# A change to a kernel

A Trainium2 kernel in raw Bass. Each change is traced through the code before it is run; then its result is given, and at the end why.

## The inputs

From the reference program:

~~~python
kernel_name = 'mk_early_fusion_embed_d2_tok_img1024_r4_65f18f'
~~~

The reference program's inputs, by name, type and shape:

~~~text
x: float32 [8, 256, 64, 2]
x_txt: int32 [8, 77]
L0_tok_log_dt: float32 [256]
L0_tok_inv_A_real: float32 [256, 64]
L0_tok_A_imag: float32 [256, 64]
L0_tok_B_ri: float32 [256, 64, 2]
L0_txt_E0: float32 [5000, 256]
L0_txt_W0: float32 [256, 256]
L0_txt_E1: float32 [5000, 64]
L0_txt_W1: float32 [64, 256]
L0_txt_E2: float32 [40257, 64]
L0_txt_W2: float32 [64, 256]
L0_attn_Wq: float32 [256, 256]
L0_attn_bq: float32 [256]
L0_attn_Wk: float32 [256, 256]
L0_attn_bk: float32 [256]
L0_attn_Wv: float32 [256, 256]
L0_attn_bv: float32 [256]
L0_attn_Wo: float32 [256, 256]
L0_attn_bo: float32 [256]
L0_attn_ln_g: float32 [256]
L0_attn_ln_b: float32 [256]
L0_ffn_Wg: float32 [4, 256, 4]
L0_ffn_bg: float32 [4, 4]
L0_ffn_W1: float32 [4, 256, 1024]
L0_ffn_b1: float32 [4, 1024]
L0_ffn_W2: float32 [4, 1024, 256]
L0_ffn_b2: float32 [4, 256]
L1_attn_Wq: float32 [256, 256]
L1_attn_bq: float32 [256]
L1_attn_Wk: float32 [256, 256]
L1_attn_bk: float32 [256]
L1_attn_Wv: float32 [256, 256]
L1_attn_bv: float32 [256]
L1_attn_Wg: float32 [256, 256]
L1_attn_bg: float32 [256]
L1_attn_Wo: float32 [256, 256]
L1_attn_bo: float32 [256]
L1_attn_gamma: float32 [256]
L1_attn_beta: float32 [256]
L1_ffn_router_w: float32 [16, 256]
L1_ffn_gate_up_proj: float32 [16, 256, 512]
L1_ffn_down_proj: float32 [16, 256, 256]
L1_ffn_shared_gate_w: float32 [1024, 256]
L1_ffn_shared_up_w: float32 [1024, 256]
L1_ffn_shared_down_w: float32 [256, 1024]
~~~

## The kernel

This version passes the check below. Parts that the changes do not touch are left out, as marked.

~~~python
from contextlib import ExitStack, contextmanager
import concourse.bass as bass
from concourse import mybir
F32 = mybir.dt.float32
F32R = mybir.dt.float32r
I32 = mybir.dt.int32
U32 = mybir.dt.uint32
ALU = mybir.AluOpType
ACT = mybir.ActivationFunctionType
AX = mybir.AxisListType
ds = bass.ds
B, SSM_ROWS, TXT_ROWS, D = 8, 256, 77, 256
S = SSM_ROWS + TXT_ROWS
CHUNK = S // 3
NCH = S // CHUNK
NT = B * NCH
T = B * S
# ... lines 18 to 27 left out
    def __init__(self, eng, sem, start=0):
        self.eng, self.sem, self.start, self.n = eng, sem, start, 0
# ... lines 30 to 59 left out
    def sem(name):
        sems.append(nc.alloc_semaphore(name=prefix + name))
        return sems[-1]
# ... lines 63 to 65 left out
def embed(nc, io, h, ident, ident_ready):
    with ExitStack() as ctx:
        def sb(name, shape, dt=F32):
            return ctx.enter_context(nc.sbuf_tensor(name, shape, dt))
        def sem(name):
            return ctx.enter_context(nc.semaphore(name))
# ... lines 72 to 84 left out
        loaded, params = sem("ssm_loaded"), sem("ssm_params")
# ... lines 86 to 91 left out
        NBAND = len(CUT) - 1
        col = (0, 256, 320, 384)
        KT = col[-1] // 128
        SLOTS = 4
        tokens = sb("txt_tokens", [TXT_ROWS, B], I32)
        row = sb("txt_row", [TXT_ROWS, NBAND, B], I32)
# ... lines 98 to 108 left out
        gathered = [sem(f"txt_gathered{n}") for n in range(SLOTS)]
# ... lines 110 to 123 left out
        def _(sp):
            sp.dma_start(tokens[:], io["x_txt"]).then_inc(t_loaded, 16)
            for half in range(2):
                rows = slice(64 * half, 64 * half + 64)
                sp.dma_start(par[rows, 0, :], io["log_dt"].rearrange("(o h) -> o h", o=1).broadcast_to([64, D])).then_inc(params, 16)
                sp.dma_start(par[rows, 1, :], io["inv_A_real"]).then_inc(params, 16)
                sp.dma_start(par[rows, 2, :], io["A_imag"]).then_inc(params, 16)
                sp.dma_start(par[rows, 3, :], io["B_ri"][0]).then_inc(params, 16)
                sp.dma_start(par[rows, 4, :], io["B_ri"][1]).then_inc(params, 16)
            sp.dma_start(sign[:], io["sign"]).then_inc(params, 16)
            sp.dma_start(ssm_x[:, 0], io["x"].rearrange("r n c h -> (r n) c h")).then_inc(loaded, 16)
            sp.dma_start(ssm_x[0:64, 1], io["x"][1]).then_inc(loaded, 16)
            sp.dma_start(ssm_x[64:128, 1], io["x"][0]).then_inc(loaded, 16)
            sp.dma_start(ident[:], io["ident"]).then_inc(ident_ready, 16)
# ... lines 138 to 162 left out
        def _(v):
            c = Chain(v, dve)
            v.sem_inc(stored, 2)
# ... lines 166 to 250 left out
            v.wait_ge(loaded, 48)
# ... lines 252 to 265 left out
            for a in range(1, NA):
                wr = w_hi[:, 0, a:a + 1, :].broadcast_to([128, B, D])
                if a == 1:
                    v.sem_inc(left_done, 1)
# ... lines 270 to 283 left out
        def _(pe):
            pe.sem_inc(multiplied, 2)
            pe.wait_ge(ident_ready, 16)
# ... lines 287 to 323 left out
        def _(g):
            def gather(b):
                for k in range(NBAND):
                    g.indirect_dma_start(
                        emb[:, b % SLOTS, col[k]:col[k + 1]], None, io[f"E{k}"],
                        bass.IndirectOffsetOnAxis(ap=row[:, k, b:b + 1].bitcast(U32), axis=0)).then_inc(gathered[b % SLOTS], 16)
# ... lines 330 to 332 left out
            for b in range(B):
                g.wait_ge(gathered[b % SLOTS], (b // SLOTS + 1) * NBAND * 16)
# ... lines 335 to 378 left out
def normalise(nc, name, src, dst_t, ident, ident_ready, known_stats=None):
    with ExitStack() as ctx:
        def sb(what, shape, dt=F32):
            return ctx.enter_context(nc.sbuf_tensor(f"{name}_{what}", shape, dt))
        def sem(what):
            return ctx.enter_context(nc.semaphore(f"{name}_{what}"))
        U = 4
# ... lines 386 to 388 left out
        rows = sb("rows", [CHUNK, U, D])
        ps = ctx.enter_context(nc.psum_tensor(f"{name}_ps", [128, U, 512], F32))
# ... lines 391 to 411 left out
        def _(act):
            act.wait_ge(var_ready, 1)
            nc.scalar.sqrt(small[:, 1, :], small[:, 0, :]).then_inc(root_done, 1)
            act.sem_inc(copied, U)
# ... lines 416 to 422 left out
        def _(pe):
            pe.wait_ge(ident_ready, 16)
            pe.sem_inc(turned, U)
# ... lines 426 to 434 left out
def linear_attention(nc, io, h, h_stats, x_t, to_zero, ident, ident_ready):
    with ExitStack() as ctx:
        def sb(name, shape, dt=F32):
            return ctx.enter_context(nc.sbuf_tensor("la_" + name, shape, dt))
        sem = ctx.enter_context(cleared_semaphores(nc, "la_"))
# ... lines 440 to 463 left out
        loaded, dve, x_copied, projected = sem("loaded"), sem("dve"), sem("x_copied"), sem("projected")
        qv_ok, k_mult, k_ok, k_max_ok = sem("qv_ok"), sem("k_mult"), sem("k_ok"), sem("k_max_ok")
        q_sub, q_exp, k_exp_ok, k_turned = sem("q_sub"), sem("q_exp"), sem("k_exp_ok"), sem("k_turned")
        k_rows_ok, q_rows_ok, q_turned, q_t_ok = sem("k_rows_ok"), sem("q_rows_ok"), sem("q_turned"), sem("q_t_ok")
        state_mult, state_ok, out_mult, out_ok = sem("state_mult"), sem("state_ok"), sem("out_mult"), sem("out_ok")
        var_ready, root_done, n_ok, n_turned = sem("var_ready"), sem("root_done"), sem("n_ok"), sem("n_turned")
# ... lines 470 to 476 stand in the diff
        NQ = 3
        TQ = NT // NQ
        def heads(ap):
            return ap.rearrange("p t (g e) -> p t g e", e=DH)
# ... lines 481 to 483 left out
        def _(sp):
            sp.dma_start(w_qv[:], io["la_w_qv"]).then_inc(loaded, 16)
            sp.dma_start(w_k[:], io["la_w_k"]).then_inc(loaded, 16)
            sp.dma_start(w_o[:], io["la_w_o"]).then_inc(loaded, 16)
            sp.dma_start(b_qv[:], io["la_b_qv"].broadcast_to([CHUNK, 2 * D])).then_inc(loaded, 16)
            sp.dma_start(b_o[:], io["la_b_o"].broadcast_to([CHUNK, D])).then_inc(loaded, 16)
            sp.dma_start(cols[:], io["la_cols"]).then_inc(loaded, 16)
            sp.dma_start(head_mask[:], io["head_mask"]).then_inc(loaded, 16)
# ... lines 492 to 498 stand in the diff
            g.memset(zeros[:], 0.0).then_inc(zero_ok, 1)
            with g.Fori(0, NT // 2) as i:
                for p in range(2):
                    t = i * 2 + p
                    g.wait_ge(projected, t + 1)
                    g.tensor_copy(x_s[:, p], x_t[:, :, ds(t * CHUNK, CHUNK)]).then_inc(x_copied, 1)
            g.wait_ge(loaded, 16 * 7)
            g.tensor_tensor(h[:], h[:], b_o[:].unsqueeze(1).broadcast_to([CHUNK, NT, D]), ALU.add).then_inc(bias_added, 1)
        @block.tensor
        def _(pe):
            for s in (projected, k_turned, state_mult, q_turned, out_mult, n_turned, o_mult):
                pe.sem_inc(s, 2)
            pe.wait_ge(loaded, 16 * 7)
            pe.wait_ge(ident_ready, 16)
# ... lines 513 to 575 left out
            def project_pair(i):
                for p in range(2):
                    t = i * 2 + p
                    pe.wait_ge(n_t_ok, t + 3)
                    pe.wait_ge(h_ok, t + 1)
# ... lines 581 to 590 left out
        def _(act):
            for s in (k_ok, q_t_ok, out_ok, n_t_ok):
                act.sem_inc(s, 2)
            act.wait_ge(loaded, 16 * 7)
# ... lines 595 to 597 left out
            with act.Fori(0, B) as b:
                for m in range(KC):
                    act.wait_ge(k_mult, b * KC + m + 1)
                    nc.scalar.activation(k_t[:, m, ds(b, 1), :].rearrange("p o s -> p (o s)"), ps[:, 2 + m, 0:S],
                                         ACT.Identity, bias=cols[:, 0, m:m + 1]).then_inc(k_ok, 1)
# ... lines 603 to 638 left out
        def _(v):
            c = Chain(v, dve)
            for s, n in ((qv_ok, 4), (k_rows_ok, 2), (state_ok, 2), (h_ok, 2)):
                v.sem_inc(s, n)
            v.wait_ge(loaded, 16 * 7)
# ... lines 644 to 709 left out
            def add_pair(i):
                for p in range(2):
                    t = i * 2 + p
                    v.wait_ge(o_mult, t + 3)
                    row = h[:, ds(t, 1), :].rearrange("p o d -> p (o d)")
                    v.tensor_tensor(row, row, ps[0:CHUNK, 2 + p, 0:D], ALU.add).then_inc(h_ok, 1)
            def stats_pair(i):
                for p in range(2):
                    t = i * 2 + p
                    v.wait_ge(h_ok, t + 3)
# ... lines 720 to 728 left out
EXPERTS, ROUNDS, FF = 4, 4, 1024
FT = FF // 128
NG2 = 2
GT = NT // NG2
WIN = 128
NW = (2 * GT * CHUNK + EXPERTS * (WIN - 1)) // WIN
# ... lines 735 to 737 left out
TW = 444
NP = T // TW // 2
TC = TW // CHUNK
def wait_if(eng, sem, count):
    if not isinstance(count, int) or count >= 1:
        eng.wait_ge(sem, count)
def recursive_mixture(nc, io, h, h_stats, x_sorted, y_sorted, h_dram, ident):
    with ExitStack() as ctx:
        def sb(name, shape, dt=F32):
            return ctx.enter_context(nc.sbuf_tensor("mo_" + name, shape, dt))
        sem = ctx.enter_context(cleared_semaphores(nc, "mo_"))
        PHASES = NG2 * ROUNDS
        GU = 2
        RING = 2 * GU
# ... lines 752 to 764 left out
        y_rows = sb("y_rows", [CHUNK, RING, 2, D])
# ... lines 766 to 768 left out
        before = sb("before", [CHUNK, 2, EXPERTS, EXPERTS])
        early = sb("early", [CHUNK, CHUNK])
        ones = sb("ones", [CHUNK, CHUNK])
        numbers = sb("numbers", [CHUNK, NW])
        fills = sb("fills", [CHUNK, MOST])
        keep = sb("keep", [CHUNK, EXPERTS * GT])
# ... lines 775 to 781 left out
        place = sb("place", [CHUNK, NG2, 2, GT], I32)
# ... lines 783 to 790 left out
        ps = ctx.enter_context(nc.psum_tensor("mo_ps", [128, 8, 512], F32))
        HID, TURN, XT, Y, GA, GL = 0, 2, 4, 5, 6, 7
        loaded, w_loaded, h_stored = sem("loaded"), [sem(f"w_loaded{n}") for n in range(4)], [sem("h_stored0"), sem("h_stored1")]
        ones_ok, dve, var_ready, root_done = sem("ones_ok"), sem("dve"), sem("var_ready"), sem("root_done")
        kept_loaded, w_hi_ok, w_lo_ok = [sem("kept_loaded0"), sem("kept_loaded1")], sem("w_hi_ok"), sem("w_lo_ok")
        half_added, row_ok, gate_turned, x_f_ok, gate_mult = (sem("half_added"), sem("row_ok"), sem("gate_turned"),
# ... lines 797 to 800 left out
        pool_step, weigh_dve, weight_ok = sem("pool_step"), sem("weigh_dve"), sem("weight_ok")
        scattered, rows_there, gathered = sem("scattered"), sem("rows_there"), [sem(f"gathered{j}") for j in range(RING)]
        x_loaded = [sem("x_loaded0"), sem("x_loaded1")]
        y_stored = [sem("y_stored0"), sem("y_stored1")]
        x_turned, x_hi_ok, x_lo_ok, hid_mult = sem("x_turned"), sem("x_hi_ok"), sem("x_lo_ok"), sem("hid_mult")
        biased, gelu_ok, g_turned = sem("biased"), sem("gelu_ok"), sem("g_turned")
        hi_ok, lo_ok, y_mult, y_ok = sem("hi_ok"), sem("lo_ok"), sem("y_mult"), sem("y_ok")
# ... lines 808 to 832 left out
        def _(sp):
            for dst, name in ((w_g, "mo_w_g"), (b_g, "mo_b_g"), (before, "before"), (early, "early"), (numbers, "mo_numbers"),
# ... lines 835 to 838 left out
                sp.dma_start(dst[:], src).then_inc(loaded, 16)
            for grp in range(NG2):
                part = slice(grp * GT, (grp + 1) * GT)
                sp.dma_start(h_dram[:, part, :], h[:, part, :]).then_inc(h_stored[grp], 16)
# ... lines 843 to 846 left out
            def load(s, q, grp, w):
                sp.wait_ge(x_turned, q + 1)
                sp.dma_start(x[:, s, :], window(x_sorted, grp, w)).then_inc(x_loaded[s], 16)
            def store(s, q, grp, w):
                sp.wait_ge(y_ok, q + 3)
                sp.dma_start(window(y_sorted, grp, w), y[:, s, :]).then_inc(y_stored[s], 16)
            def phase(ph, grp, rnd):
                for w in range(NW):
# ... lines 855 to 857 left out
                    elif not is_last(ph):
                        if w + 2 == NW:
                            sp.wait_ge(scattered, (ph + 2) * 16 * 2 * GT)
                            sp.sem_inc(rows_there, 1)
# ... lines 862 to 866 left out
            sp.wait_ge(scattered, 16 * 2 * GT)
# ... lines 868 to 874 left out
        def _(gp):
            def arrived(*waits):
                for s, n in waits:
                    gp.wait_ge(s, n)
                gp.sem_inc(pool_step, 1)
            def scatter(ex, grp):
                arrived((place_ok, ex + 1), (row_ok, ex * GT + GT))
                for t in range(GT):
                    for k in range(2):
                        gp.indirect_dma_start(x_sorted[grp], bass.IndirectOffsetOnAxis(ap=place[:, grp, k, t:t + 1].bitcast(U32), axis=0),
                                              row_of(grp, t), None).then_inc(scattered, 16)
# ... lines 886 to 1066 left out
        def _(v):
# ... lines 1068 to 1132 left out
            def set_places(ex, grp):
# ... lines 1134 to 1164 left out
                to = win_expert[:, slot_of(grp, 0):slot_of(grp, NW)]
# ... lines 1166 to 1177 left out
                v.tensor_copy(place[:, grp], place_f[:]).then_inc(place_ok, 1)
# ... lines 1179 to 1206 left out
            def keep_y(s, q, e, stores):
                v.wait_ge(y_mult, q * 2 + 4)
                wait_if(v, y_stored[s], stores * 16)
                v.tensor_tensor(y[:, s, :], ps[:, Y, 256 * s:256 * s + D], b2[:, ds(e, 1), :].rearrange("p o d -> p (o d)"),
                                ALU.add).then_inc(y_ok, 1)
# ... lines 1212 to 1257 left out
            part = h[:, 0:GT, :]
            v.wait_ge(row_ok, (PHASES + 1) * GT)
            v.wait_ge(kept_loaded[0], 16)
            v.tensor_tensor(part, part, kept(0), ALU.add).then_inc(kept_added, 1)
            v.wait_ge(kept_added, 1)
            for t in range(GT):
                v.bn_stats(h_stats[:, t, :], h[:, t, :]).then_inc(stats_ok, 1)
            v.wait_ge(kept_loaded[1], 16)
            for b in range(GB):
# ... lines 1267 to 1271 left out
                for t in ts:
                    v.wait_ge(half_added, PHASES * GT - GT + t + 1)
                    v.scalar_tensor_tensor(h[:, GT + t, :], last_rows[:, t, 1, :], weight[:, 1, 1, t:t + 1],
                                           last_rows[:, t, 0, :], ALU.mult, ALU.add).then_inc(row_ok, 1)
                part = slice(b * GU, (b + 1) * GU)
                v.wait_ge(row_ok, (PHASES + 1) * GT + (b + 1) * GU)
                v.tensor_tensor(h[:, GT:NT, :][:, part, :], h[:, GT:NT, :][:, part, :], kept(1)[:, part, :], ALU.add).then_inc(kept_added, 1)
                v.wait_ge(kept_added, b + 2)
                for t in ts:
                    v.bn_stats(h_stats[:, GT + t, :], h[:, GT + t, :]).then_inc(stats_ok, 1)
def retention(nc, io, h, x_t, ident):
    with ExitStack() as ctx:
        def sb(name, shape, dt=F32):
            return ctx.enter_context(nc.sbuf_tensor("re_" + name, shape, dt))
        def sem(name):
            return ctx.enter_context(nc.semaphore("re_" + name))
        U = 2 * NCH
# ... lines 1289 to 1310 left out
        rows = sb("rows", [CHUNK, 2, D])
        ps = ctx.enter_context(nc.psum_tensor("re_ps", [128, 8, 512], F32))
        QK, VG, TURN, SC, OUT, ST = 0, 1, 2, 3, 5, 7
        loaded, dve, x_copied, projected = sem("loaded"), sem("dve"), sem("x_copied"), sem("projected")
# ... lines 1315 to 1317 left out
        pool_step, stats_ok, n_ok, r_ok, n_turned, n_t_ok, o_mult, h_ok = sem("pool_step"), sem("stats_ok"), sem("n_ok"), sem("r_ok"), sem("n_turned"), sem("n_t_ok"), sem("o_mult"), sem("h_ok")
        block = ctx.enter_context(nc.Block())
        @block.sync
        def _(sp):
            sp.dma_start(w[:], io["re_w"]).then_inc(loaded, 16)
            sp.dma_start(w_o[:], io["re_w_o"]).then_inc(loaded, 16)
            sp.dma_start(bias[:], io["re_bias"].broadcast_to([CHUNK, 4 * D])).then_inc(loaded, 16)
            sp.dma_start(rows3[:], io["re_rows3"].broadcast_to([CHUNK, 3, D])).then_inc(loaded, 16)
            sp.dma_start(decay[:], io["decay"]).then_inc(loaded, 16)
            sp.dma_start(causal[:], io["causal"]).then_inc(loaded, 16)
            sp.dma_start(head_mask[:], io["head_mask"]).then_inc(loaded, 16)
            sp.dma_start(head_of[:], io["head_of"]).then_inc(loaded, 16)
# ... lines 1330 to 1346 left out
        def _(g):
            g.wait_ge(loaded, LOADED)
            def take_x(t, u):
                g.wait_ge(projected, t + 1)
                g.tensor_copy(x_s[:, u % 2], x_t[:, :, ds(t * CHUNK, CHUNK)]).then_inc(x_copied, 1)
            def gates(t):
                g.wait_ge(gates_ready, t + 1)
                g.wait_ge(out_mult, t + 3)
                g.sem_inc(pool_step, 1)
                v_at, g_at, row = one(vg, t)[:, 0:D], one(vg, t)[:, D:2 * D], one(h, t)
                g.tensor_tensor(v_at, g_at, rows3[:, 2, :], ALU.mult).then_inc(gate_ok, 1)
                g.tensor_tensor(row, row, rows3[:, 0, :], ALU.add).then_inc(gate_ok, 1)
                g.wait_ge(gate_ok, t * 3 + 1)
                g.sem_inc(pool_step, 1)
# ... lines 1361 to 1379 left out
        def _(pe):
            for s, n in ((projected, 2), (sc_mult, 2 * NG), (out_mult, 2), (n_turned, 2), (o_mult, 2)):
                pe.sem_inc(s, n)
            pe.wait_ge(loaded, LOADED)
# ... lines 1384 to 1446 left out
            def project_pair(i):
                for p in range(2):
                    t = i * 2 + p
                    pe.wait_ge(n_t_ok, t + 3)
                    pe.wait_ge(h_ok, t + 1)
# ... lines 1452 to 1461 left out
        def _(act):
            for s, n in ((qk_t_ok, 1), (out_ok, 2), (n_t_ok, 2)):
                act.sem_inc(s, n)
# ... lines 1465 to 1487 left out
        def _(v):
            for s, n in ((qkvg_ok, 1), (sc_ok, 2), (h_ok, 2)):
                v.sem_inc(s, n)
            c = Chain(v, dve)
            v.wait_ge(loaded, LOADED)
# ... lines 1493 to 1504 left out
            def mask_scores(t, u):
                v.wait_ge(out_mult, t + 2)
                if u % NCH > 0:
                    v.tensor_tensor(state[:], ps[:, ST, 0:D].rearrange("p (m e) -> p m e", m=KC),
                                    head_mask[:].unsqueeze(1).broadcast_to([128, KC, 128]), ALU.mult).then_inc(st_ok, 1)
                for n in range(NG):
                    v.wait_ge(sc_mult, t * NG + n + 1 + 2 * NG)
                    v.tensor_tensor(sc[:, GH * n:GH * n + GH, :],
                                    ps[0:CHUNK, SC + n % 2, 0:GH * CHUNK].rearrange("p (g i) -> p g i", g=GH),
                                    causal[:].unsqueeze(1).broadcast_to([CHUNK, GH, CHUNK]), ALU.mult).then_inc(sc_ok, 1)
# ... lines 1515 to 1536 left out
            def rows_pair(i):
# ... lines 1538 to 1542 left out
                for p in range(2):
                    v.wait_ge(r_ok, i * 4 + p + 1)
                    v.tensor_tensor(rows[:, p, :], rows[:, p, :], one(vg, i * 2 + p)[:, D:2 * D], ALU.mult).then_inc(r_ok, 1)
                for p in range(2):
                    v.wait_ge(r_ok, i * 4 + p + 3)
                    v.tensor_tensor(rows[:, p, :], rows[:, p, :], one(vg, i * 2 + p)[:, 0:D], ALU.add).then_inc(n_ok, 1)
            def add_pair(i):
                for p in range(2):
                    t = i * 2 + p
                    v.wait_ge(o_mult, t + 3)
                    row = h[:, ds(t, 1), :].rearrange("p o d -> p (o d)")
                    v.tensor_tensor(row, row, ps[0:CHUNK, 2 + p, 0:D], ALU.add).then_inc(h_ok, 1)
            rows_pair(0)
            with v.Fori(0, NT // 2 - 1) as i:
                rows_pair(i + 1)
                add_pair(i)
            add_pair(NT // 2 - 1)
NEXP, EF, SF = 16, 256, 1024
ST = SF // 128
# ... lines 1562 to 1568 stand in the diff
        def sem(name):
            return ctx.enter_context(nc.semaphore("sh_" + name))
        w_hi, w_lo = sb("w_hi", [128, SHW], F32R), sb("w_lo", [128, SHW], F32R)
# ... lines 1572 to 1578 stand in the diff
        lg = sb("lg", [CHUNK, NT, NEXP])
        hot = sb("hot", [CHUNK, NT, NEXP])
        early = sb("early", [CHUNK, CHUNK])
        ones = sb("ones", [CHUNK, CHUNK])
        numbers = sb("numbers", [CHUNK, NEXP + G_TILES])
        keep = sb("keep", [CHUNK, NEXP * NT])
        ends = sb("ends", [CHUNK, 4, NEXP])
        ends_i = sb("ends_i", [CHUNK, NEXP], I32)
# ... lines 1587 to 1590 left out
        rows = sb("rows", [CHUNK, 2, D])
        y_f = big[:, 4 * TW:6 * TW].rearrange("p (m t) -> p m t", m=KC)
        ps = ctx.enter_context(nc.psum_tensor("sh_ps", [128, 8, 512], F32))
        GATE, UP, Y, XT = 0, 2, 4, 6
        loaded, gu_loaded, lo_ok_w, hi_ok_w = (sem("loaded"), sem("gu_loaded"),
                                                                sem("lo_ok_w"), sem("hi_ok_w"))
        staged = [sem("staged0"), sem("staged1")]
        dve, var_ready, root_done, rows_ok, r_turned, r_t_ok = (sem("dve"), sem("var_ready"), sem("root_done"), sem("rows_ok"),
# ... lines 1599 to 1605 stand in the diff
        block = ctx.enter_context(nc.Block())
        WH = SHW // 2
        raw = w_gu[:].rearrange("p e k f -> p (e k f)")[:, 0:SHW]
        Y_FREE = ST + 1
        w1 = [w[:, 0:ST * 2 * KC * 128].rearrange("p (f u k c) -> p f u k c", f=ST, u=2, k=KC) for w in (w_hi, w_lo)]
# ... lines 1611 to 1613 left out
        def all_tiles(eng, tile):
            tile(0, 0)
            with eng.Fori(0, NP - 1) as i:
                tile(i * 2 + 1, 1)
                tile(i * 2 + 2, 0)
# ... lines 1619 to 1625 stand in the diff
                sp.dma_start(raw[:, WH * n:WH * n + WH], io["sh_w"][:, WH * n:WH * n + WH]).then_inc(staged[n], 16)
            sp.wait_ge(lo_ok_w, 2)
            sp.dma_start(w_gu[:], io["ex_gu"]).then_inc(gu_loaded, 16)
            sp.wait_ge(gu_loaded, 16)
        @block.gpsimd
        def _(gp):
            for n in range(2):
                at = slice(WH * n, WH * n + WH)
# ... lines 1634 to 1649 stand in the diff
                    pe.wait_ge(rows_ok, t + 1)
                    pe.wait_ge(r_t_ok, t + 1)
                    for k in range(KC):
                        mm = pe.transpose(ps[:, p, k * CHUNK:(k + 1) * CHUNK], rows[:, p, 128 * k:128 * k + 128],
                                          ident[0:CHUNK, 0:CHUNK])
                    mm.then_inc(r_turned, 1)
            def logits_pair(i):
                for p in range(2):
# ... lines 1658 to 1660 left out
                    for k in range(KC):
                        mm = pe.matmul(ps[0:CHUNK, 2 + p, 0:NEXP], x_f[:, p, k * CHUNK:(k + 1) * CHUNK], router[:, k, :],
# ... lines 1663 to 1673 left out
            pe.wait_ge(scale_ok, 2)
            pe.wait_ge(lo_ok_w, 2)
            def back(j):
                pe.wait_ge(y_f_ok, j + 2)
                pe.wait_ge(h_ok, j + 1)
                pe.wait_ge(x_f_ok, (2 * NP if is_at(j, 2 * NP - 1) else j + 2) * TC + 2)
# ... lines 1680 to 1684 left out
            def turn(j, c):
                pe.wait_ge(rows2_ok, j * TC + c + 1)
                pe.wait_ge(x_f_ok, j * TC + c + 1)
                wait_if(pe, h_ok, j)
# ... lines 1689 to 1692 left out
            def tile(j, p):
                pe.wait_ge(x_lo_ok, j + 2)
                for k in range(ST + 2):
                    if k < ST:
                        q = j * ST + k
                        pe.wait_ge(prod_ok, q + 1)
# ... lines 1699 to 1706 left out
                    if k >= 2:
# ... lines 1708 to 1713 left out
                        mm.then_inc(y_mult, 1)
# ... lines 1715 to 1723 left out
        def _(act):
            for s, n in ((r_t_ok, 2), (x_f_ok, 2), (y_f_ok, 1)):
                act.sem_inc(s, n)
# ... lines 1727 to 1731 left out
            with act.Fori(0, NT // 2) as i:
                for p in range(2):
                    t = i * 2 + p
                    act.wait_ge(r_turned, t + 3)
                    act.wait_ge(lg_mult, t + 1)
                    nc.scalar.copy(x_f[:, p, 0:KC * CHUNK], ps[:, p, 0:KC * CHUNK]).then_inc(r_t_ok, 1)
# ... lines 1738 to 1744 stand in the diff
                act.wait_ge(hid_mult, q + 1)
                nc.scalar.activation(g[:, k % 2, :], ps[:, GATE + k % 2, 0:TW], ACT.Silu).then_inc(silu_ok, 1)
                act.wait_ge(prod_ok, q + 3)
                act.wait_ge(y_mult, q + ST)
                nc.scalar.copy(g_hi[:, k % 2, :], pr[:, k % 2, :]).then_inc(hi_ok, 1)
            def keep_x(j, c):
                act.wait_ge(x_lo_ok, j + 1)
                act.wait_ge(turned, j * TC + c + 3)
                nc.scalar.copy(x_f[:, :, c * CHUNK:(c + 1) * CHUNK],
                               ps[:, XT + c % 2, 0:KC * CHUNK].rearrange("p (k t) -> p k t", k=KC)).then_inc(x_f_ok, 1)
            def part_x(j, p):
                act.wait_ge(x_f_ok, j * TC + TC + 2)
                act.wait_ge(y_mult, j * ST + 1)
                nc.scalar.copy(x_hi[:, p], x_f[:]).then_inc(x_hi_ok, 1)
            def tile(j, p):
# ... lines 1760 to 1768 left out
                act.wait_ge(y_mult, j * ST + ST + Y_FREE)
                act.wait_ge(back_turned, j + 1)
                nc.scalar.copy(y_f[:], ps[:, Y:Y + KC, 0:TW]).then_inc(y_f_ok, 1)
# ... lines 1772 to 1774 left out
            act.wait_ge(scale_ok, 2)
            all_tiles(act, tile)
        @block.vector
        def _(v):
            for s, n in ((lg_ok, 2), (x_lo_ok, 1), (prod_ok, 2), (lo_ok, 2), (h_ok, 1)):
                v.sem_inc(s, n)
# ... lines 1781 to 1786 left out
            def row_tile(t, slot):
                return v.tensor_scalar(rows[:, slot, :], h[:, ds(t, 1), :].rearrange("p o d -> p (o d)"),
# ... lines 1789 to 1796 left out
                    v.tensor_copy(lg[:, ds(i * 2 + p, 1), :].rearrange("p o e -> p (o e)"),
                                  ps[0:CHUNK, 2 + p, 0:NEXP]).then_inc(lg_ok, 1)
            rows_pair(0)
            with v.Fori(0, NT // 2 - 1) as i:
                rows_pair(i + 1)
# ... lines 1802 to 1808 stand in the diff
            v.wait_ge(score_arg, 1)
            number = numbers[:, 0:NEXP].unsqueeze(1).broadcast_to(by_e)
            c.step(v.tensor_tensor(hot[:], lg[:], small[:, 3, :].unsqueeze(2).broadcast_to(by_e), ALU.is_ge))
            c.wait()
            c.step(v.tensor_tensor(lg[:], hot[:], number, ALU.mult))
# ... lines 1814 to 1816 left out
            v.tensor_tensor(hot[:], number, small[:, 5, :].unsqueeze(2).broadcast_to(by_e), ALU.is_equal).then_inc(hot_ok, 1)
# ... lines 1818 to 1851 left out
            v.tensor_copy(place[:], small[:, 3, :]).then_inc(scale_ok, 1)
# ... lines 1853 to 1861 left out
            v.scalar_tensor_tensor(small[:, 5, :], mv[:, :, 0], -1.0, small[:, 4, :], ALU.mult, ALU.mult).then_inc(scale_ok, 1)
            def place_row(j, c):
                v.wait_ge(turned, j * TC + c + 1)
                row_tile(j * TC + c, c % 2).then_inc(rows2_ok, 1)
# ... lines 1866 to 1868 left out
            def add_back(j):
                v.wait_ge(back_turned, j + 2)
                v.wait_ge(x_rows_ok, NT)
                out = h[:, ds(j * TC, TC), :].rearrange("p (a b) d -> p a (b d)", a=2)
                v.tensor_tensor(out, out, ps[0:CHUNK, XT:XT + 2, :], ALU.add).then_inc(h_ok, 1)
            def tile(j, p):
                for k in range(ST + 1):
                    if k < ST:
# ... lines 1877 to 1879 left out
                        v.tensor_tensor(pr[:, k % 2, :], g[:, k % 2, :], ps[:, UP + k % 2, 0:TW], ALU.mult).then_inc(prod_ok, 1)
                    if k >= 1:
                        q = j * ST + k - 1
                        v.wait_ge(hi_ok, q + 1)
                        v.wait_ge(y_mult, q + ST)
# ... lines 1885 to 1888 left out
                    if 2 <= k < 2 + TC and not is_at(j, 2 * NP - 1):
                        place_row(j + 1, k - 2)
                    if k == 3 + TC and not is_at(j, 2 * NP - 1):
                        rest_x(j + 1, 1 - p)
            for c in range(TC):
                place_row(0, c)
# ... lines 1895 to 1901 stand in the diff
        def sem(name):
# ... lines 1903 to 1926 stand in the diff
        def all_tiles(eng, body):
            for u in range(U):
                body(0, u)
            with eng.Fori(1, G_TILES // U - 1) as i:
                for u in range(U):
                    body(i, u)
            for u in range(U):
# ... lines 1934 to 1961 stand in the diff
                pe.sem_inc(s, n)
            def expert(q):
                return pe.value_load(tile_expert[0:1, ds(q, 1)], min_val=0, max_val=NEXP - 1)
            def turn_x(q, u, loads):
                pe.wait_ge(x_loaded[u % XS], loads * 16)
                pe.wait_ge(x_t_ok, q + 1)
                for k in range(KC):
                    mm = pe.transpose(ps[:, XT + u % 2, ROWS * k:ROWS * k + ROWS], x[:, u % XS, 128 * k:128 * k + 128], ident[:])
                mm.then_inc(x_turned, 1)
            def gate_up(q, u, e):
                pe.wait_ge(x_t_ok, q + 3)
                pe.wait_ge(prod_ok, q + 1)
                for k in range(KC):
                    mm = pe.matmul(ps[0:ROWS, GU + u % 2, :], x_t[:, u % 2, k, :],
                                   w_gu[:, ds(e, 1), k, :].rearrange("p o f -> p (o f)"), start=(k == 0), stop=(k == KC - 1))
                mm.then_inc(gu_mult, 1)
            def turn_prod(q, u):
                pe.wait_ge(prod_ok, q + 3)
                pe.wait_ge(p_t_ok, q + 1)
                for k in range(EF // 128):
                    mm = pe.transpose(ps[:, PT + u % 2, ROWS * k:ROWS * k + ROWS], pr[:, u % 2, 128 * k:128 * k + 128], ident[:])
                mm.then_inc(p_turned, 1)
            def down(q, u, e):
                pe.wait_ge(p_t_ok, q + 3)
                pe.wait_ge(y_ok, q + 1)
# ... lines 1987 to 1989 left out
                mm.then_inc(y_mult, 1)
# ... lines 1991 to 2013 left out
        def _(act):
            for s, n in ((x_t_ok, 2), (p_t_ok, 2)):
                act.sem_inc(s, n)
            def keep_x(q, u):
                act.wait_ge(x_turned, q + 1 + XS)
                act.wait_ge(gu_mult, q + 1)
                nc.scalar.copy(x_t[:, u % 2].rearrange("p k t -> p (k t)"), ps[:, XT + u % 2, 0:KC * ROWS]).then_inc(x_t_ok, 1)
            def keep_prod(q, u):
                act.wait_ge(p_turned, q + 3)
                act.wait_ge(y_mult, q + 1)
                nc.scalar.copy(pr_t[:, u % 2].rearrange("p k t -> p (k t)"), ps[:, PT + u % 2, 0:EF]).then_inc(p_t_ok, 1)
            def body(i, u):
# ... lines 2026 to 2029 left out
                act.wait_ge(prod_ok, q + 1)
                nc.scalar.activation(g[:, u % 2, :], ps[0:ROWS, GU + u % 2, 0:EF], ACT.Silu).then_inc(silu_ok, 1)
                if not is_at(q, G_TILES - 1):
                    keep_x(q + 1, u + 1)
            keep_x(0, 0)
            all_tiles(act, body)
            keep_prod(G_TILES - 1, U - 1)
        @block.vector
# ... lines 2038 to 2059 stand in the diff
        h_stats = ctx.enter_context(nc.sbuf_tensor("h_stats", [CHUNK, NT, 6], F32))
        ident = ctx.enter_context(nc.sbuf_tensor("ident", [128, 128], F32))
# ... lines 2062 to 2073 stand in the diff
            normalise(nc, "n2", h, x_t, ident, ident_ready, h_stats)
            retention(nc, io, h, x_t, ident)
# ... lines 2076 to 2083 stand in the diff
    def pairs(w):
        return w.reshape(w.shape[0] // 128, 128, -1).transpose(1, 0, 2)
    io = {
        "x": f("x").transpose(3, 2, 0, 1), "log_dt": f("L0_tok_log_dt"), "inv_A_real": f("L0_tok_inv_A_real").T,
        "A_imag": f("L0_tok_A_imag").T, "B_ri": f("L0_tok_B_ri").transpose(2, 1, 0),
        "sign": np.repeat(np.array([[1.0], [-1.0]], np.float32), MODES, axis=0),
        "x_txt": f("x_txt").T, "W_txt": np.concatenate([f("L0_txt_W0"), f("L0_txt_W1"), f("L0_txt_W2")]).reshape(3, 128, D).transpose(1, 0, 2),
        "E0": f("L0_txt_E0"), "E1": f("L0_txt_E1"), "E2": f("L0_txt_E2"),
        "la_w_qv": pairs(np.concatenate([f("L0_attn_Wq").T, f("L0_attn_Wv").T], axis=1)),
        "la_w_k": pairs(f("L0_attn_Wk").T), "la_w_o": pairs(f("L0_attn_Wo").T),
        "la_b_qv": np.concatenate([f("L0_attn_bq"), f("L0_attn_bv")])[None], "la_b_o": f("L0_attn_bo")[None],
        "la_cols": np.stack([f("L0_attn_bk"), f("L0_attn_ln_g"), f("L0_attn_ln_b")]).reshape(3, KC, 128).transpose(2, 0, 1),
        "head_mask": np.kron(np.eye(8, dtype=np.float32), np.ones((16, 16), np.float32)),
        "mo_w": np.concatenate([
# ... lines 2098 to 2102 left out
        "mo_keep": (np.arange(EXPERTS * GT) % GT != 0).astype(np.float32)[None],
        "before": np.stack([np.tri(EXPERTS, k=-1), np.tri(EXPERTS, k=-1).T]).astype(np.float32)[None],
        "re_w": pairs(np.concatenate([f("L1_attn_W" + n) for n in "qkvg"], axis=1)), "re_w_o": pairs(f("L1_attn_Wo")),
        "re_bias": np.concatenate([f("L1_attn_b" + n) for n in "qkvg"])[None],
        "re_rows3": np.stack([f("L1_attn_bo"), f("L1_attn_gamma"), f("L1_attn_beta")])[None],
        "decay": np.stack([0.25 * 0.99 ** np.arange(S), 0.99 ** -np.arange(S).astype(np.float64)], axis=1)
        .astype(np.float32).reshape(NCH, CHUNK, 2).transpose(1, 0, 2),
        "causal": np.tri(CHUNK, dtype=np.float32).T, "head_of": np.kron(np.eye(8, dtype=np.float32), np.ones((16, 1), np.float32)),
        "router": pairs(f("L1_ffn_router_w").T), "early": np.tri(CHUNK, k=-1, dtype=np.float32).T,
        "keep": (np.arange(NEXP * NT) % NT != 0).astype(np.float32)[None],
        "numbers": np.concatenate([np.arange(NEXP) - NEXP, np.arange(G_TILES)]).astype(np.float32)[None],
        "sh_w": np.concatenate([
            np.stack([f("L1_ffn_shared_gate_w"), f("L1_ffn_shared_up_w")]).reshape(2, ST, 128, KC, 128)
            .transpose(4, 1, 0, 3, 2).reshape(128, -1),
# ... lines 2117 to 2122 stand in the diff
def kernel(**inputs):
    import concourse.bacc as _bacc
    from concourse.bass_utils import run_bass_kernel_spmd as _run
    nc = _bacc.Bacc("TRN2", target_bir_lowering=False, num_devices=1)
    arrays, io = {}, {}
    for name, a in host_arrays(inputs).items():
        arrays[f"in_{name}_dram"] = a
        io[name] = nc.dram_tensor(f"in_{name}_dram", a.shape, mybir.dt.from_np(a.dtype), kind="ExternalInput").ap()
    out = nc.dram_tensor("out_0_dram", (B, S, D), F32, kind="ExternalOutput").ap()
# ... lines 2132 to 2134 left out
~~~

## The check

Each version is built for the chip and then run in the instruction-level simulator with its race detector on. The run must end, and the outputs must be finite and agree with the reference within bounds. A version can fail by a data race, a semaphore race, a deadlock, NaN or inf, wrong values, a read of memory that it has not written, or a refusal by the build. The simulator fills memory that was never written with NaN and refuses most reads of bytes that still belong to an earlier tile. The race detector takes semaphore waits and drains, with what follows from them, as order. Queue order serves between TensorE's matmuls and transposes, except in the row-tile case below; on another engine it does not order a compute instruction's write after an earlier compute instruction's read, whatever the distance. It also counts as data races, when nothing orders them, two engines on one PSUM bank and 32-partition quadrant, reads included; two matmuls from different row tiles of one tiling mode into one bank and quadrant; and two Pool instructions in which different Q7 cores both read or both write the same 16 partitions, the cores being counted from each operand's start partition. A wait on an engine's compute instruction covers its earlier compute instructions. Most reads of SBUF or PSUM bytes last written under another tensor's name are refused, padding included.

## Change 1, to the kernel above

~~~diff
--- before.py
+++ after.py
@@ -470,7 +470,7 @@
         n_t_ok, o_mult, h_ok, bias_added = sem("n_t_ok"), sem("o_mult"), sem("h_ok"), sem("bias_added")
         k_inv_ok, zero_ok, zeroed = sem("k_inv_ok"), sem("zero_ok"), sem("zeroed")
         k_red, stats_ok = sem("k_red"), sem("stats_ok")
-        zeros = sb("zeros", [128, D])
+        zeros = sb("zeros", [128, D + 1])
         ps = ctx.enter_context(nc.psum_tensor("la_ps", [128, 8, 512], F32))
         block = ctx.enter_context(nc.Block())
         QV_BANKS = (0, 1, 4, 5)
@@ -492,7 +492,7 @@
             sp.wait_ge(zero_ok, 1)
             for ap in to_zero:
                 sp.dma_start(ap.rearrange("(p n) d -> p n d", p=128),
-                             zeros[:].unsqueeze(1).broadcast_to([128, ap.shape[0] // 128, D])).then_inc(zeroed, 16)
+                             zeros[:, 0:ap.shape[1]].unsqueeze(1).broadcast_to([128, ap.shape[0] // 128, ap.shape[1]])).then_inc(zeroed, 16)
             sp.wait_ge(zeroed, 16 * len(to_zero))
         @block.gpsimd
         def _(g):
@@ -1562,7 +1562,10 @@
 ROWS = 128
 G_TILES = (T + NEXP * (ROWS - 1)) // ROWS
 SHW = ST * (2 * KC * 128 + D)
-def route_and_share(nc, io, h, x_sorted, place, tile_expert, w_gu, ident):
+FAR = 4096
+def scatter_row(nc, rows, to, place, t):
+    return nc.gpsimd.indirect_dma_start(to, bass.IndirectOffsetOnAxis(ap=place[:, t:t + 1].bitcast(U32), axis=0), rows[:, t, :], None)
+def route_and_share(nc, io, h, x_sorted, h_sorted, h_scattered, place, tile_expert, w_gu, ident):
     with ExitStack() as ctx:
         def sb(name, shape, dt=F32):
             return ctx.enter_context(nc.sbuf_tensor("sh_" + name, shape, dt))
@@ -1572,7 +1575,8 @@
         stats = sb("stats", [CHUNK, NT, 6])
         mv = sb("mv", [CHUNK, NT, 2])
         small = sb("small", [CHUNK, 6, NT])
-        x_rows = sb("x_rows", [CHUNK, NT, D])
+        x_rows = sb("x_rows", [CHUNK, NT, D + 1])
+        ids = sb("ids", [CHUNK, NT])
         x_f = sb("x_f", [128, KC, TW])
         x_hi, x_lo = sb("x_hi", [128, 2, KC, TW], F32R), sb("x_lo", [128, 2, KC, TW], F32R)
         router = sb("router", [128, KC, NEXP])
@@ -1599,7 +1603,8 @@
                                                                 sem("r_turned"), sem("r_t_ok"))
         lg_mult, lg_ok, hot_ok, counted, score_arg, score_ok = (sem("lg_mult"), sem("lg_ok"), sem("hot_ok"), sem("counted"),
                                                                 sem("score_arg"), sem("score_ok"))
-        scale_ok, x_rows_ok, scattered = sem("scale_ok"), sem("x_rows_ok"), sem("scattered")
+        scale_ok, x_rows_ok, scattered, ids_ok, pool_step = (sem("scale_ok"), sem("x_rows_ok"), sem("scattered"), sem("ids_ok"),
+                                                             sem("pool_step"))
         rows2_ok, turned, x_f_ok, x_hi_ok, x_lo_ok = sem("rows2_ok"), sem("turned"), sem("x_f_ok"), sem("x_hi_ok"), sem("x_lo_ok")
         hid_mult, silu_ok, prod_ok, hi_ok, lo_ok = sem("hid_mult"), sem("silu_ok"), sem("prod_ok"), sem("hi_ok"), sem("lo_ok")
         y_mult, y_f_ok, back_turned, h_ok = sem("y_mult"), sem("y_f_ok"), sem("back_turned"), sem("h_ok")
@@ -1619,7 +1624,7 @@
             tile(2 * NP - 1, 1)
         @block.sync
         def _(sp):
-            for dst, name in ((router, "router"), (early, "early"), (keep, "keep"), (numbers, "numbers")):
+            for dst, name in ((router, "router"), (early, "early"), (keep, "keep"), (numbers, "numbers"), (ids, "ids")):
                 src = io[name]
                 sp.dma_start(dst[:], src if src.shape[0] > 1 else src.broadcast_to([CHUNK, src.shape[1]])).then_inc(loaded, 16)
             for n in range(2):
@@ -1634,16 +1639,23 @@
                 gp.wait_ge(hi_ok_w, n + 1)
                 gp.tensor_tensor(w_lo[:, at], raw[:, at], w_hi[:, at].bitcast(F32), ALU.subtract).then_inc(lo_ok_w, 1)
             gp.wait_ge(scale_ok, 2)
+            gp.wait_ge(ids_ok, 1)
+            gp.sem_inc(pool_step, 1)
             for t in range(NT):
                 gp.wait_ge(x_rows_ok, t + 1)
                 gp.indirect_dma_start(x_sorted, bass.IndirectOffsetOnAxis(ap=place[:, t:t + 1].bitcast(U32), axis=0),
                                       x_rows[:, t, :], None).then_inc(scattered, 16)
+            for j in range(2 * NP - 1):
+                gp.wait_ge(h_ok, j + 2)
+                gp.sem_inc(pool_step, 1)
+                for t in range(j * TC, (j + 1) * TC):
+                    scatter_row(nc, h, h_sorted, place, t).then_inc(h_scattered, 16)
             gp.wait_ge(scattered, 16 * NT)
         @block.tensor
         def _(pe):
             for s, n in ((r_turned, 2), (lg_mult, 2), (turned, 2), (y_mult, Y_FREE), (back_turned, 1)):
                 pe.sem_inc(s, n)
-            pe.wait_ge(loaded, 16 * 4)
+            pe.wait_ge(loaded, 16 * 5)
             def turn_pair(i):
                 for p in range(2):
                     t = i * 2 + p
@@ -1738,7 +1750,7 @@
             act.wait_ge(score_arg, 1)
             nc.scalar.activation(small[:, 4, :], small[:, 3, :], ACT.Sigmoid).then_inc(score_ok, 1)
             def scaled_rows(t):
-                nc.scalar.activation(x_rows[:, t, :], h[:, t, :], ACT.Identity,
+                nc.scalar.activation(x_rows[:, t, 0:D], h[:, t, :], ACT.Identity,
                                      bias=small[:, 5, t:t + 1], scale=small[:, 4, t:t + 1]).then_inc(x_rows_ok, 1)
             def silu(j, k):
                 q = j * ST + k
@@ -1802,7 +1814,8 @@
                 keep_logits(i)
             keep_logits(NT // 2 - 1)
             v.wait_ge(lg_ok, NT + 2)
-            v.wait_ge(loaded, 16 * 4)
+            v.wait_ge(loaded, 16 * 5)
+            v.tensor_copy(x_rows[:, :, D], ids[:]).then_inc(ids_ok, 1)
             by_e = [CHUNK, NT, NEXP]
             tables = big[0:CHUNK, 0:4 * NT * NEXP].rearrange("p (a n) -> p a n", a=4)
             v.tensor_reduce(small[:, 3, :], lg[:], AX.X, ALU.max).then_inc(score_arg, 1)
@@ -1895,7 +1908,7 @@
             rest_x(0, 0)
             all_tiles(v, tile)
             add_back(2 * NP - 1)
-def routed_experts(nc, io, h, out, x_sorted, y_sorted, place, tile_expert, w_gu, ident):
+def routed_experts(nc, io, h, out, x_sorted, h_sorted, h_scattered, place, tile_expert, w_gu, ident):
     with ExitStack() as ctx:
         def sb(name, shape, dt=F32):
             return ctx.enter_context(nc.sbuf_tensor("ex_" + name, shape, dt))
@@ -1903,24 +1916,21 @@
             return ctx.enter_context(nc.semaphore("ex_" + name))
         U = 6
         XS = 3
-        NGATHER = 6
-        TG = NT // NGATHER
         w_d = sb("w_d", [128, NEXP, EF // 128, D])
-        x = sb("x", [ROWS, XS, D])
+        x = sb("x", [ROWS, XS, D + 1])
+        h_rows = sb("h_rows", [ROWS, XS, D])
+        row = sb("row", [ROWS, G_TILES], I32)
         x_t = sb("x_t", [128, 2, KC, ROWS])
         g = sb("g", [ROWS, 2, EF])
         pr = sb("pr", [ROWS, 2, EF])
         pr_t = sb("pr_t", [128, 2, EF // 128, ROWS])
         y = sb("y", [ROWS, G_TILES, D])
-        y_rows = sb("y_rows", [CHUNK, NT, D])
         ps = ctx.enter_context(nc.psum_tensor("ex_ps", [128, 8, 512], F32))
         XT, GU, PT, Y = 0, 2, 4, 6
         w_loaded, x_turned, x_t_ok, gu_mult, silu_ok = sem("w_loaded"), sem("x_turned"), sem("x_t_ok"), sem("gu_mult"), sem("silu_ok")
-        x_loaded = [sem(f"x_loaded{u}") for u in range(XS)]
-        prod_ok, p_turned, p_t_ok, y_mult, y_ok, y_stored = (sem("prod_ok"), sem("p_turned"), sem("p_t_ok"), sem("y_mult"),
-                                                             sem("y_ok"), sem("y_stored"))
-        gathered = [sem(f"gathered{n}") for n in range(NGATHER)]
-        h_ok, out_stored = sem("h_ok"), sem("out_stored")
+        x_loaded, h_loaded = [sem(f"x_loaded{u}") for u in range(XS)], [sem(f"h_loaded{u}") for u in range(XS)]
+        prod_ok, p_turned, p_t_ok, y_mult, y_ok = sem("prod_ok"), sem("p_turned"), sem("p_t_ok"), sem("y_mult"), sem("y_ok")
+        row_ok, pool_step, out_stored = sem("row_ok"), sem("pool_step"), sem("out_stored")
         block = ctx.enter_context(nc.Block())
         def is_at(q, n):
             return isinstance(q, int) and q == n
@@ -1934,28 +1944,33 @@
                 body(G_TILES // U - 1, u)
         @block.sync
         def _(sp):
-            with sp.Fori(0, G_TILES // U) as i:
-                for u in range(U):
-                    q = i * U + u
-                    sp.wait_ge(x_turned, q + 1)
-                    sp.dma_start(x[:, u % XS, :], x_sorted[ds(q * ROWS, ROWS), :]).then_inc(x_loaded[u % XS], 16)
-            for n in range(NGATHER):
-                sp.wait_ge(h_ok, n + 1)
-                sp.dma_start(out.rearrange("c (j p) d -> p (c j) d", p=CHUNK)[:, TG * n:TG * n + TG, :],
-                             h[:, TG * n:TG * n + TG, :]).then_inc(out_stored, 16)
-            sp.wait_ge(out_stored, 16 * NGATHER)
+            def load(q):
+                wait_if(sp, x_turned, XS + q - XS + 1)
+                wait_if(sp, row_ok, q - XS + 1)
+                sp.dma_start(x[:, q % XS, :], x_sorted[q * ROWS:q * ROWS + ROWS, :]).then_inc(x_loaded[q % XS], 16)
+            def load_h(q):
+                wait_if(sp, y_ok, q - XS + 1 + 2 if q >= XS else 0)
+                sp.dma_start(h_rows[:, q % XS, :], h_sorted[q * ROWS:q * ROWS + ROWS, :]).then_inc(h_loaded[q % XS], 16)
+            for q in range(XS):
+                load(q)
+            sp.wait_ge(h_scattered, 16 * NT)
+            for q in range(XS):
+                load_h(q)
+            for q in range(XS, G_TILES):
+                load(q)
+                load_h(q)
         @block.gpsimd
         def _(gp):
             gp.dma_start(w_d[:], io["ex_d"]).then_inc(w_loaded, 16)
-            with gp.Fori(0, G_TILES // U) as i:
-                for u in range(U):
-                    q = i * U + u
-                    gp.wait_ge(y_ok, q + 3)
-                    gp.dma_start(y_sorted[ds(q * ROWS, ROWS), :], y[:, ds(q, 1), :].rearrange("p o d -> p (o d)")).then_inc(y_stored, 16)
-            gp.wait_ge(y_stored, 16 * G_TILES)
-            for t in range(NT):
-                gp.indirect_dma_start(y_rows[:, t, :], None, y_sorted,
-                                      bass.IndirectOffsetOnAxis(ap=place[:, t:t + 1].bitcast(U32), axis=0)).then_inc(gathered[t // TG], 16)
+            for t in range(NT - TC, NT):
+                scatter_row(nc, h, h_sorted, place, t).then_inc(h_scattered, 16)
+            to = out.rearrange("c s d -> (c s) d")
+            for q in range(G_TILES):
+                gp.wait_ge(y_ok, q + 3)
+                gp.sem_inc(pool_step, 1)
+                gp.indirect_dma_start(to, bass.IndirectOffsetOnAxis(ap=row[:, q:q + 1].bitcast(U32), axis=0), y[:, q, :], None,
+                                      bounds_check=T - 1, oob_is_err=False).then_inc(out_stored, 16)
+            gp.wait_ge(out_stored, 16 * G_TILES)
         @block.tensor
         def _(pe):
             for s, n in ((x_turned, XS), (gu_mult, 2), (p_turned, 2), (y_mult, 2)):
@@ -2038,22 +2053,24 @@
         def _(v):
             for s, n in ((prod_ok, 2), (y_ok, 2)):
                 v.sem_inc(s, n)
-            def keep_y(q, u):
+            def keep_row(q, i, u):
+                v.wait_ge(x_loaded[u % XS], (i * (U // XS) + u // XS + 1) * 16)
+                v.tensor_scalar(row[:, ds(q, 1)], x[:, u % XS, D:D + 1], float(FAR), None, ALU.add).then_inc(row_ok, 1)
+            def keep_y(q, i, u):
                 v.wait_ge(y_mult, q + 3)
-                v.tensor_copy(y[:, ds(q, 1), :].rearrange("p o d -> p (o d)"), ps[0:ROWS, Y + u % 2, 0:D]).then_inc(y_ok, 1)
+                v.wait_ge(h_loaded[u % XS], (i * (U // XS) + u // XS + 1) * 16)
+                v.tensor_tensor(y[:, ds(q, 1), :].rearrange("p o d -> p (o d)"), ps[0:ROWS, Y + u % 2, 0:D], h_rows[:, u % XS, :],
+                                ALU.add).then_inc(y_ok, 1)
             def body(i, u):
                 q = i * U + u
+                keep_row(q, i, u)
                 v.wait_ge(silu_ok, q + 1)
                 v.wait_ge(p_turned, q + 1)
                 v.tensor_tensor(pr[:, u % 2, :], g[:, u % 2, :], ps[0:ROWS, GU + u % 2, EF:2 * EF], ALU.mult).then_inc(prod_ok, 1)
                 if not is_at(q, 0):
-                    keep_y(q - 1, u - 1)
+                    keep_y(q - 1, i if u else i - 1, (u - 1) % U)
             all_tiles(v, body)
-            keep_y(G_TILES - 1, U - 1)
-            for n in range(NGATHER):
-                v.wait_ge(gathered[n], 16 * TG)
-                part = h[:, TG * n:TG * n + TG, :]
-                v.tensor_tensor(part, part, y_rows[:, TG * n:TG * n + TG, :], ALU.add).then_inc(h_ok, 1)
+            keep_y(G_TILES - 1, G_TILES // U - 1, U - 1)
 def build(nc, io, out):
     with ExitStack() as ctx:
         h = ctx.enter_context(nc.sbuf_tensor("h", [CHUNK, NT, D], F32))
@@ -2062,12 +2079,12 @@
         ident_ready = ctx.enter_context(nc.semaphore("ident_ready"))
         mx_sorted, my_sorted = ([nc.dram_tensor(f"m{n}_sorted{grp}", (SORTED, D), F32, kind="Internal").ap()
                                  for grp in range(NG2)] for n in "xy")
-        x_sorted = nc.dram_tensor("x_sorted", (G_TILES * ROWS, D), F32, kind="Internal").ap()
-        y_sorted = nc.dram_tensor("y_sorted", (G_TILES * ROWS, D), F32, kind="Internal").ap()
+        x_sorted = nc.dram_tensor("x_sorted", (G_TILES * ROWS, D + 1), F32, kind="Internal").ap()
+        h_sorted = nc.dram_tensor("h_sorted", (G_TILES * ROWS, D), F32, kind="Internal").ap()
         embed(nc, io, h, ident, ident_ready)
         with nc.sbuf_tensor("x0_t", [128, KC, T], F32) as x_t:
             normalise(nc, "n0", h, x_t, ident, ident_ready)
-            linear_attention(nc, io, h, h_stats, x_t, mx_sorted + [x_sorted], ident, ident_ready)
+            linear_attention(nc, io, h, h_stats, x_t, mx_sorted + [x_sorted, h_sorted], ident, ident_ready)
         h_dram = nc.dram_tensor("h_rows", (CHUNK, NT, D), F32, kind="Internal").ap()
         recursive_mixture(nc, io, h, h_stats, mx_sorted, my_sorted, h_dram, ident)
         with nc.sbuf_tensor("x2_t", [128, KC, T], F32) as x_t:
@@ -2076,8 +2093,9 @@
         place = ctx.enter_context(nc.sbuf_tensor("place", [CHUNK, NT], I32))
         tile_expert = ctx.enter_context(nc.sbuf_tensor("tile_expert", [CHUNK, G_TILES], I32))
         w_gu = ctx.enter_context(nc.sbuf_tensor("ex_w_gu", [128, NEXP, KC, 2 * EF], F32))
-        route_and_share(nc, io, h, x_sorted, place, tile_expert, w_gu, ident)
-        routed_experts(nc, io, h, out, x_sorted, y_sorted, place, tile_expert, w_gu, ident)
+        h_scattered = ctx.enter_context(nc.semaphore("h_scattered"))
+        route_and_share(nc, io, h, x_sorted, h_sorted, h_scattered, place, tile_expert, w_gu, ident)
+        routed_experts(nc, io, h, out, x_sorted, h_sorted, h_scattered, place, tile_expert, w_gu, ident)
 def host_arrays(inputs):
     import numpy as np
     f = lambda n: np.asarray(inputs[n])
@@ -2117,6 +2135,7 @@
             f("L1_ffn_shared_down_w").T.reshape(ST, 128, D).transpose(1, 0, 2).reshape(128, -1)], axis=1),
         "ex_gu": f("L1_ffn_gate_up_proj").reshape(NEXP, KC, 128, 2 * EF).transpose(2, 0, 1, 3),
         "ex_d": f("L1_ffn_down_proj").reshape(NEXP, EF // 128, 128, D).transpose(2, 0, 1, 3),
+        "ids": np.arange(T, dtype=np.float32).reshape(NT, CHUNK).T - FAR,
         "ident": np.eye(128, dtype=np.float32),
     }
     return {k: np.ascontiguousarray(v) for k, v in io.items()}
~~~

### Trace

1. The diff in order.
- `zeros` grows to [128, 257]. The zeroing source becomes `zeros[:, 0:ap.shape[1]]`.
- `FAR`, `scatter_row` and new parameters are added.
- `x_rows` grows to [111, 24, 257]. `ids` [111, 24] and semaphores `ids_ok`, `pool_step` are new.
- SP loads `ids`, and the `loaded` waits go from 64 to 80.
- Pool waits `ids_ok`, then scatters h rows for tiles 0..4 after `h_ok`.
- ACT writes only `x_rows[:, t, 0:D]`. Vector writes column D.
- The expert phase drops `y_rows`, `y_stored`, `gathered`, `h_ok` and `y_sorted`. It adds `h_rows`, `row`, `h_loaded`, `row_ok`, `pool_step`.
- SP is unrolled. Pool scatters h tiles 20..23, then y straight to `out` with a bounds check. Vector gains `keep_row`, and `keep_y` adds h.
- `x_sorted` is 257 wide, `h_sorted` is new and zeroed, `h_scattered` spans both phases. The host supplies `ids`.

2. Constants: CHUNK 111, NT 24, T 2664. G_TILES = (2664 + 2032) // 128 = 36, so sorted buffers have 4608 rows. TW 444, TC 4, NP 3, six shared tiles. U 6, XS 3.

3. Is every sorted byte initialised? Zeroing gives 36 rows per partition from a 257-wide or 256-wide slice. 257 fits the new `zeros`, which `g.memset(zeros[:], 0.0)` fills before `zero_ok`. SP waits `16 * len(to_zero)`, and `h_sorted` is in the list. The mixture buffers still take 0:256. The zeroing ends in an earlier block, before any scatter.

4. Who writes `x_rows[:, :, D]`? `v.tensor_copy(x_rows[:, :, D], ids[:])` covers [111, 24] after `loaded` reaches 80, which needs all five loads. ACT writes disjoint bytes. Pool's first scatter follows `gp.wait_ge(ids_ok, 1)` and each follows `x_rows_ok >= t + 1`. All 257 elements are thus written under the right name. `ids` has 111 rows, so no broadcast is made. No printed `loaded` wait of this phase remains at 64.

5. Could the new Pool waits block something? `ids_ok` needs only Vector's progress after the logits, and Pool's low-part work (`lo_ok_w`) comes before. The h loop waits `h_ok >= j + 2`. Vector starts it at 1 and `add_back(j)` brings it to j + 2: 2 for j = 0, 6 for j = 4. After the loop Pool only waits `scattered`. No printed consumer in the phase waits for an h scatter, so no cycle appears.

6. Does a scatter of h race with a later add? Tile j covers h columns 4j..4j+3, and `add_back(j + 1)` touches the next four. `place` is written by the tensor_copy whose `scale_ok` increment precedes the second one, and Pool waits 2. The last four tiles, 20..23, are scattered in the next block, after `add_back(5)`. The scatters issued before the block edge read `h` and `place`, both allocated in `build`, and the changed expert phase no longer writes h.

7. Is `h_scattered` met only by the full set? Five tiles times 4 gives 20 increments of 16, plus 4 more: 384 = `16 * NT`. SP waits exactly that total before any `load_h`. Partial sums of in-flight DMAs cannot satisfy it, which meets the Trainium skill's warning on DMA semaphores (DMA: Bandwidth & Descriptors). The 4 late scatters follow only `w_d`'s issue on Pool, so SP's wait ends.

8. Does `load` protect its slots? `wait_if(sp, x_turned, XS + q - XS + 1)` is q + 1. `x_turned` starts at 3 and `turn_x(q-3)` brings it to q + 1. At q = 3 that is 4; at q = 35 it is 36, from turn 32. The other reader is `keep_row(q-3)`, giving `row_ok` = q - 2, which is the second wait. Both readers are closed before overwrite.

9. Do Vector's DMA counts match? Tile q = 6i + u uses slot u % 3 and load number q // 3 + 1 = 2i + u // 3 + 1. For q = 0: 16. For q = 20 (i 3, u 2): 7 loads, 112. For q = 35: 10 + 1 + 1 = 12, 192. The next load on a slot needs this tile's `row_ok` and turn, so no two DMAs of one slot mix.

10. The deferred `keep_y` at u = 0: q = 30 gives `keep_y(29, 4, 5)`. Bank Y + 5 % 2 = Y + 1, matching the odd tile. `h_rows` slot 2 matches 29 % 3. Count 4*2 + 1 + 1 = 10 equals 29 // 3 + 1. At i = 0, u = 0 it is skipped. In the loop, i = 1 gives i - 1 = 0, tile 5, count 2. The final call is `keep_y(35, 5, 5)`, count 12.

11. `load_h(q)` waits `y_ok >= q` for q >= 3. `y_ok` starts at 2 and `keep_y(q-3)` makes it q, so the slot's reader is done. Is the interleaving a deadlock? `load(4)` sits behind `load_h(3)`, which needs `keep_y(0)`. That runs in Vector body 1 after `keep_row(1)`, with loads 0 to 3 already issued before `load_h(3)`. It holds if PE turns at most three tiles ahead of `down`. PE's body is left out; `x_t_ok` waits and ACT's `keep_x(q + 1, u + 1)`, itself gated by `gu_mult`, show x_t prepared one ahead with two slots. `turn_x(q)` waits `x_t_ok >= q + 1`, keeping transposes within two of kept tiles. So the chain advances at the start, in the middle and at the end.

12. Is `row` right? Scattered rows hold t*111 + p - 4096; adding 4096.0 is exact in fp32 and gives b*333 + s, the flattened `(c s)` row. Padding holds 0 and becomes 4096, above `bounds_check=T - 1` = 2663, with `oob_is_err=False`. The 2664 ids each occur once, as `place` is one slot per token, so `out` is fully written with no repeated index. The Trainium skill warns of repeated scatter indices; only dropped ones repeat here.

13. Does Pool see `row` and `y`? It waits `y_ok >= q + 3`, the increment of `keep_y(q)`. `keep_row(q)` is earlier on Vector and is covered by that wait. Each q has its own `y` and `row` column, so nothing is overwritten under a scatter. The end wait is 16 * 36, all stores.

14. Operands: `keep_y` has one PSUM input and one SBUF input, both from partition 0, output SBUF. `keep_row` reads fp32 SBUF and writes int32. Scatters touch SBUF and DRAM only. PSUM traffic is otherwise unchanged.

15. Space: the expert phase loses 24576 bytes of `y_rows` and gains 3072 + 144 + 12. The shared phase gains 96 + 96 bytes. Its total cannot be formed, since lines 1587 to 1590 are left out; a printed sum stands near 203 thousand bytes without the hidden buffers, against about 212992. The growth is small, but this remains a little open.

16. Values: out = routed y + h, the sum of the old tail, with h final after `add_back`. Each token's h goes to the same `place` as its x, so rows pair.

17. Weighing: no fault was found. The riskiest new access is the scatter of `y` through `row` into `out`, closed by `gp.wait_ge(y_ok, q + 3)` together with the bounds check. Smaller doubts are the hidden space total and PE's unseen order. The forecast is that the version passes.

Verdict before the run: it passes the check (chance of passing: 84 in 100).

### Result

The version passed the check. It also gave the right result on a Trainium2 chip.

## Why change 1 passed

A near version produced NaN or inf:

~~~text
NonfiniteError: h_sorted has 1024 nan elements, 3.125%
~~~

From that version to this one:

~~~diff
--- before.py
+++ after.py
@@ -2085,5 +2085,5 @@
         with nc.sbuf_tensor("x0_t", [128, KC, T], F32) as x_t:
             normalise(nc, "n0", h, x_t, ident, ident_ready)
-            linear_attention(nc, io, h, h_stats, x_t, mx_sorted + [x_sorted], ident, ident_ready)
+            linear_attention(nc, io, h, h_stats, x_t, mx_sorted + [x_sorted, h_sorted], ident, ident_ready)
         h_dram = nc.dram_tensor("h_rows", (CHUNK, NT, D), F32, kind="Internal").ap()
         recursive_mixture(nc, io, h, h_stats, mx_sorted, my_sorted, h_dram, ident)
~~~

The place most likely to break is padding in `h_sorted`. The buffer has 36 * 128 = 4608 rows, and the scatters through `place` write only 2664 of them. Yet `load_h` copies whole 128-row tiles, and `keep_y` adds every row of `h_rows`, so 1944 rows come from no token. `mx_sorted + [x_sorted, h_sorted]` in the call of `linear_attention` keeps them finite: SP writes each listed buffer from `zeros` and waits `zeroed` at `16 * len(to_zero)`, in a block before the scatters. Only then do token rows replace zeros.

The near version differs in that list alone. Its message, 1024 NaN elements at 3.125%, fits one 128 x 256 tile of 32768 elements in which 4 rows were never written. The rule comes from the stated check: memory never written holds NaN, and here reading it fails.

In `x_sorted` the zero in column D does further work: `keep_row` turns it into 4096, above `bounds_check=T - 1`, so a padding row is not stored to `out`. Since padding results are dropped there, the missing zeros likely would not have reached `out` on a chip; that is not run.

The trace in hindsight. The forecast was right. Step 3 decided it: it asks whether every sorted byte is initialised and finds `h_sorted` in the zeroing list, though it does not count the 1944 padding rows that depend on it.

One step is false. Step 15 says "near 203 thousand bytes without the hidden buffers". The printed allocations alone add up to 192664 bytes; 203320 is reached only by adding the 10656 bytes that the view up to `6 * TW` requires of `big`, whose allocation is left out.

Step 15's space doubt and step 11's proviso on PE's order rested on left-out lines; the result settles both for this version.

To carry over. When a change adds a scattered DRAM buffer that is read back in whole tiles, count the rows that no index reaches and find the line that writes them before the first read.
